# A change to a kernel

A Trainium2 kernel in Tile for eight cores. Each change is traced through the code before it is run; then its result is given, and at the end why.

## The inputs

From the reference program:

~~~python
kernel_name = 'mk_adaln_d1_jaxref_r8_79fd5a'
_drawn_inputs = setup_float32
def setup_float32(seed: int=0):
    np.random.seed(seed)
    _w = jnp.asarray
    def _L0_attn_setup():
        import jax, jax.numpy as jnp
        import numpy as np
        B, S, E = (2, 256, 128)
        H, W_SIZE = (16, 128)
        D = E // H
        key = jax.random.key(0)
        ks = jax.random.split(key, 7)
        std = 1.0 / np.sqrt(E)
        return {'x': jax.random.normal(ks[0], (B, S, E), dtype=jnp.float32), 'Wq': jax.random.normal(ks[1], (E, E), dtype=jnp.float32) * std, 'bq': jax.random.normal(ks[2], (E,), dtype=jnp.float32) * std, 'Wk': jax.random.normal(ks[3], (E, E), dtype=jnp.float32) * std, 'bk': jax.random.normal(ks[4], (E,), dtype=jnp.float32) * std, 'Wv': jax.random.normal(ks[5], (E, E), dtype=jnp.float32) * std, 'bv': jax.random.normal(ks[6], (E,), dtype=jnp.float32) * std}
    _L0_attn_in = _L0_attn_setup()
    def _L0_ffn_setup():
        import jax, jax.numpy as jnp
        import numpy as np
        D_MODEL = 128
        N_EXPERTS = 8
        TOP_K = 2
        FFN_HIDDEN = 4 * D_MODEL
        key = jax.random.key(0)
        ks = jax.random.split(key, 6)
        def xavier(k, shape):
            fan_in, fan_out = (shape[-2], shape[-1])
            lim = jnp.sqrt(6.0 / (fan_in + fan_out))
            return jax.random.uniform(k, shape, jnp.float32, -lim, lim)
        x = jax.random.normal(ks[0], (4, 256, D_MODEL), jnp.float32)
        w_gate = xavier(ks[1], (N_EXPERTS, D_MODEL))
        W1 = xavier(ks[2], (N_EXPERTS, D_MODEL, FFN_HIDDEN))
        b1 = jnp.zeros((N_EXPERTS, FFN_HIDDEN), jnp.float32)
        W2 = xavier(ks[3], (N_EXPERTS, FFN_HIDDEN, D_MODEL))
        b2 = jnp.zeros((N_EXPERTS, D_MODEL), jnp.float32)
        return {'x': x, 'w_gate': w_gate, 'W1': W1, 'b1': b1, 'W2': W2, 'b2': b2}
    _L0_ffn_in = _L0_ffn_setup()
    _L0_c = _w((lambda *s: np.random.randn(*s).astype(np.float32) * 0.05)(32, 128))
    _L0_wmod = _w((lambda *s: np.random.randn(*s).astype(np.float32) * 0.05)(128, 6 * 128) * 128 ** (-0.5))
    _d = {'L0_attn_x': _L0_attn_in['x'], 'L0_attn_Wq': _L0_attn_in['Wq'], 'L0_attn_bq': _L0_attn_in['bq'], 'L0_attn_Wk': _L0_attn_in['Wk'], 'L0_attn_bk': _L0_attn_in['bk'], 'L0_attn_Wv': _L0_attn_in['Wv'], 'L0_attn_bv': _L0_attn_in['bv'], 'L0_ffn_w_gate': _L0_ffn_in['w_gate'], 'L0_ffn_W1': _L0_ffn_in['W1'], 'L0_ffn_b1': _L0_ffn_in['b1'], 'L0_ffn_W2': _L0_ffn_in['W2'], 'L0_ffn_b2': _L0_ffn_in['b2'], 'L0_c': _L0_c, 'L0_wmod': _L0_wmod}
    _x0 = _d['L0_attn_x']
    _d['L0_attn_x'] = jax.random.normal(jax.random.fold_in(jax.random.key(0), 1), (32, 256, 128), dtype=_x0.dtype)
    del _x0
    return _d
def setup_float32(seed=0):
    import zlib
    import numpy as np
    out = dict(_drawn_inputs(seed))
    spreads = {'L0_ffn_b1': (0.0, 0.764), 'L0_ffn_b2': (0.0, 0.611)}
    factors = {'L0_attn_bq': 8.0, 'L0_attn_bk': 8.0, 'L0_attn_bv': 8.0}
    for name, (base, spread) in spreads.items():
        noise = np.random.default_rng([zlib.crc32(name.encode()), seed]).standard_normal(out[name].shape)
        drawn = base * np.exp(spread * noise) if base else spread * noise
        out[name] = jnp.asarray(drawn.astype(out[name].dtype))
    for name, factor in factors.items():
        out[name] = (out[name] * factor).astype(out[name].dtype)
    return out
def setup_inputs():
    return {k: jnp.asarray(v).astype(jnp.bfloat16) for k, v in setup_float32(0).items()}
~~~

## The kernel

This version passes the check below.

~~~python
import concourse.bass as bass
from concourse import mybir
from concourse.bass import MemoryType
F32 = mybir.dt.float32
BF16 = mybir.dt.bfloat16
I32 = mybir.dt.int32
ALU = mybir.AluOpType
ACTF = mybir.ActivationFunctionType
ENG = mybir.EngineType
AXX = mybir.AxisListType.X
NB = 4
S = 256
E = 128
H = 16
D = 8
NX = 8
HC = 4
SCALE = float(D) ** -0.5
LIMIT = 128
def input_shard_spec():
    shard = ("core_a", "core_b", "hbm")
    return {"L0_attn_x": (shard, None, None), "L0_c": (shard, None)}
def kernel(tc, ins, outs):
    nc = tc.nc
    x, out = ins["L0_attn_x"], outs[0]
    with (
        tc.sbuf_pool(name="const", bufs=1) as cp,
        tc.sbuf_pool(name="work", bufs=2) as wp,
        tc.sbuf_pool(name="probs", bufs=7) as pp,
        tc.sbuf_pool(name="gel", bufs=10) as gp,
        tc.psum_pool(name="ps_s", bufs=3) as ps_s,
        tc.psum_pool(name="ps_o", bufs=1) as ps_o,
        tc.psum_pool(name="ps_t", bufs=1) as ps_t,
    ):
        xn = cp.tile([128, 2, NB, E], BF16, name="xn")
        xr = cp.tile([128, NB, 2, E], BF16, name="xr")
        c_sb = cp.tile([NB, E], BF16, name="c_sb")
        wq_sb = cp.tile([128, 3, E], BF16, name="wq_sb")
        wmod_sb = cp.tile([128, 6, E], BF16, name="wmod_sb")
        w1_sb = cp.tile([128, NX, 512], BF16, name="w1_sb")
        w2_sb = cp.tile([128, NX * HC, E], BF16, name="w2_sb")
        b1_sb = cp.tile([NX * HC, 128], BF16, name="b1_sb")
        b2_sb = cp.tile([NX, E], BF16, name="b2_sb")
        wg_sb = cp.tile([NX, E], BF16, name="wg_sb")
        b16 = cp.tile([16, 3, D], BF16, name="b16")
        xv = x.rearrange("b (i p) e -> i p b e", p=128)
        nc.sync.dma_start(out=xn[:, 0], in_=xv[0])
        nc.scalar.dma_start(out=c_sb[:], in_=ins["L0_c"][:, :])
        nc.scalar.dma_start(out=wmod_sb[:], in_=ins["L0_wmod"].rearrange("k (n e) -> k n e", n=6))
        for i, n in ((1, "k"), (0, "q"), (2, "v")):
            nc.sync.dma_start(out=b16[:, i, :], in_=ins["L0_attn_b" + n].rearrange("(g d) -> g d", d=D))
            nc.sync.dma_start(out=wq_sb[:, i, :], in_=ins["L0_attn_W" + n][:, :])
        nc.sync.dma_start(out=xn[:, 1], in_=xv[1])
        nc.sync.dma_start(out=xr[:], in_=x.rearrange("b (p r) e -> p b r e", r=2))
        nc.sync.dma_start(out=wg_sb[:], in_=ins["L0_ffn_w_gate"][:, :])
        nc.sync.dma_start(out=b1_sb[:], in_=ins["L0_ffn_b1"].rearrange("e (h p) -> (e h) p", p=128))
        nc.sync.dma_start(out=b2_sb[:], in_=ins["L0_ffn_b2"][:, :])
        nc.sync.dma_start(out=w1_sb[:], in_=ins["L0_ffn_W1"].rearrange("e d h -> d e h"))
        nc.sync.dma_start(out=w2_sb[:], in_=ins["L0_ffn_W2"].rearrange("e (h p) d -> p (e h) d", p=128))
        ident = cp.tile([128, 128], BF16, name="ident")
        nc.gpsimd.memset(ident[:], 0.0)
        nc.gpsimd.affine_select(out=ident[:], in_=ident[:], pattern=[[-1, 128]], compare_op=ALU.not_equal, fill=1.0, base=0, channel_multiplier=1)
        warm = cp.tile([128, 512], BF16, name="warm")
        nc.vector.memset(warm[:], 0.0)
        scr = cp.tile([128, 1], F32, name="scr")
        nc.scalar.activation(scr[:], warm[:, 0:1], ACTF.Exp)
        wpad = cp.tile([128, 3, 16, 32], BF16, name="wpad")
        nc.vector.memset(wpad[:], 0.0)
        bpad = cp.tile([16, 3, 4, 32], BF16, name="bpad")
        nc.vector.memset(bpad[:], 0.0)
        e16 = cp.tile([16, 16, 64], BF16, name="e16")
        nc.vector.memset(e16[:], 0.0)
        nc.gpsimd.affine_select(out=e16[:], in_=e16[:], pattern=[[-1, 16], [0, 64]], compare_op=ALU.not_equal, fill=1.0, base=0, channel_multiplier=1)
        half8 = cp.tile([128, 8], F32, name="half8")
        nc.vector.memset(half8[:], -0.5)
        ones1 = cp.tile([128, 1], BF16, name="ones1")
        nc.vector.memset(ones1[:], 1.0)
        vT = cp.tile([128, S, H], BF16, name="vT")
        qT = cp.tile([128, S, H], BF16, name="qT")
        kT = cp.tile([128, S, H], BF16, name="kT")
        v_sb = cp.tile([128, NB, H, 2, 9], BF16, name="v_sb")
        m01 = cp.tile([128, 2, S], F32, name="m01")
        ms = tc.manual_schedule(engines={ENG.PE, ENG.Activation, ENG.DVE, ENG.Pool})
        ms.__enter__()
        in_s = [True]
        def tps(dtype=F32, shape=(128, 512), name="t"):
            if in_s[0]:
                return ps_s.tile(list(shape), dtype, name=name, tag="s")
            return ps_t.tile(list(shape), dtype, name=name, tag="t")
        def dummy(n, ap):
            for _ in range(n):
                nc.tensor.matmul(ap, warm[:, 0:128], warm[:], start=True, stop=True)
        warm_ps = ps_o.tile([128, 512], F32, name="warm_ps", tag="o")
        dummy(5, warm_ps[:])
        pc = tps(BF16, (128, 8), name="p_c")
        nc.tensor.transpose(pc[:, 0:NB], c_sb[:], ident[0:NB, 0:NB])
        th_ = cp.tile([128, NB], F32, name="th_")
        nc.scalar.activation(th_[:], pc[:, 0:NB], ACTF.Tanh, scale=0.5)
        silu2 = cp.tile([128, NB], BF16, name="silu2")
        def stats2(srcs, tag):
            n = len(srcs)
            st = wp.tile([128, n, 6], F32, name="st", tag="st" + tag)
            mv = wp.tile([128, n, 2], F32, name="mv", tag="mv" + tag)
            rs = wp.tile([128, n], F32, name="rs", tag="rs" + tag)
            for i, s in enumerate(srcs):
                nc.vector.bn_stats(st[:, i, :], s)
            for i in range(n):
                nc.vector.bn_aggr(mv[:, i, :], st[:, i, :])
            nc.vector.tensor_scalar(rs[:], mv[:, :, 1], 1e-5, None, ALU.add)
            return mv, rs
        def rsqrt(rs):
            n = rs.shape[1]
            nc.gpsimd.tensor_tensor(rs[:], rs[:], half8[:, 0:n], ALU.pow)
        def weight_T(i):
            p = tps(BF16, (128, 128), name="p_w")
            nc.tensor.transpose(p[:], wq_sb[:, i, :], ident[:])
            return p
        pk = weight_T(1)
        nc.scalar.copy(wpad[:, 1, :, 0:D], pk[:].rearrange("p (g d) -> p g d", d=D))
        pq = weight_T(0)
        nc.scalar.copy(wpad[:, 0, :, 0:D], pq[:].rearrange("p (g d) -> p g d", d=D))
        dummy(2, warm_ps[:])
        ln0 = []
        for k in range(2):
            ln0.append(stats2([xn[:, 0, b, :] for b in (2 * k, 2 * k + 1)], "a%d" % k))
            rsqrt(ln0[k][1])
            if k == 0:
                nc.vector.scalar_tensor_tensor(silu2[:], th_[:], 1.0, pc[:, 0:NB], ALU.add, ALU.mult)
        pm = tps(F32, (128, 6, NB), name="pm")
        for n in range(6):
            nc.tensor.matmul(pm[:, n, :], wmod_sb[:, n, :], silu2[:], start=True, stop=True)
        dummy(2, warm_ps[:])
        mod = cp.tile([128, 6, NB], F32, name="mod")
        bsp = cp.tile([128, 3, 16], F32, name="bsp")
        def bias_pad(i):
            nc.vector.tensor_copy(bpad[:, i, :, 0:D], b16[:, i, :][:, None, :].to_broadcast([16, 4, D]))
        def bias_setup():
            pbs = tps(F32, (128, 3, 16), name="p_bs")
            for i in (0, 1, 2):
                nc.tensor.matmul(pbs[:, i, :], bpad[:, i].rearrange("g c d -> g (c d)"), ident[0:16, 0:16], start=True, stop=True)
            nc.vector.tensor_copy(bsp[:], pbs[:])
        def late_consts():
            nc.gpsimd.memset(v_sb[:, :, :, :, 8:9], 1.0)
            nc.gpsimd.memset(m01[:], 1.0)
            nc.gpsimd.affine_select(out=m01[:], in_=m01[:], pattern=[[-1, 2], [1, S]], compare_op=ALU.is_ge, fill=0.0, base=128, channel_multiplier=-2)
            nc.gpsimd.affine_select(out=m01[:], in_=m01[:], pattern=[[1, 2], [-1, S]], compare_op=ALU.is_gt, fill=0.0, base=128, channel_multiplier=2)
        hT = cp.tile([128, NB, S], BF16, name="hT")
        def ln1_z(th, k, mv, rs):
            z = wp.tile([128, 2, E], BF16, name="z1", tag="z1%d" % k)
            for i in range(2):
                nc.vector.tensor_scalar(z[:, i, :], xn[:, th, 2 * k + i, :], mv[:, i, 0:1], rs[:, i : i + 1], ALU.subtract, ALU.mult)
            return z
        def ln1_T(z):
            p = tps(BF16, (128, 2, 128), name="p_z")
            for i in range(2):
                nc.tensor.transpose(p[:, i, :], z[:, i, :], ident[:])
            return p
        def ln1_evac(th, k, p, act):
            for i in range(2):
                b = 2 * k + i
                dst = hT[:, b, th * 128 : th * 128 + 128]
                if act:
                    nc.scalar.activation(dst, p[:, i, :], ACTF.Identity, scale=mod[:, 1, b : b + 1], bias=mod[:, 0, b : b + 1])
                else:
                    nc.vector.tensor_scalar(dst, p[:, i, :], mod[:, 1, b : b + 1], mod[:, 0, b : b + 1], ALU.mult, ALU.add)
        bias_pad(1)
        z0 = ln1_z(0, 0, *ln0[0])
        nc.vector.tensor_scalar(mod[:], pm[:], 0.5, None, ALU.mult)
        nc.vector.tensor_scalar(mod[:, 1::3, :], mod[:, 1::3, :], 1.0, None, ALU.add)
        bias_pad(0)
        bias_pad(2)
        z1 = ln1_z(0, 1, *ln0[1])
        in_s[0] = False
        pk0 = [ps_t.tile([128, 8, 64], F32, name="p_k0", tag="t"), ps_o.tile([128, 8, 64], F32, name="p_k1", tag="o")]
        in_s[0] = True
        QKV = (qT, kT, vT)
        def spread_mm(p, i, tq, gh, first):
            for gi in range(8):
                for c in range(NB):
                    nc.tensor.matmul(p[32 * c : 32 * c + 32, gi, :], wpad[:, i, gh * 8 + gi, :], hT[:, c, tq * 64 : tq * 64 + 64], start=first, stop=first or gi == 7)
        def bias_mm(p, i, gh):
            for c in range(NB):
                nc.tensor.matmul(p[32 * c : 32 * c + 32].rearrange("p g t -> p (g t)"), bpad[:, i, c, :], e16[:, gh * 8 : gh * 8 + 8, :].rearrange("p g t -> p (g t)"), start=True, stop=False)
        def spread_out(p, i, tq, gh, eng):
            dst = QKV[i][:, tq * 64 : tq * 64 + 64, gh * 8 : gh * 8 + 8].rearrange("p t g -> p g t")
            if eng == "a":
                nc.scalar.copy(dst, p)
            else:
                nc.vector.tensor_tensor(dst, p, bsp[:, i, gh * 8 : gh * 8 + 8][:, :, None].to_broadcast([128, 8, 64]), ALU.add)
        def spread(i, tq, gh, eng="v"):
            p = tps(F32, (128, 8, 64), name="p_sp")
            if eng == "a":
                bias_mm(p, i, gh)
            spread_mm(p, i, tq, gh, eng != "a")
            spread_out(p[:], i, tq, gh, eng)
        def v_heads(tq):
            pv = tps(F32, (128, 256), name="p_v")
            for k in range(8):
                h, jb = tq * 4 + k // 2, k % 2
                nc.tensor.matmul(
                    pv[:, k * 32 : (k + 1) * 32],
                    vT[:, h * 16 + jb * 8 : h * 16 + jb * 8 + 8, :].rearrange("p t g -> p (t g)"),
                    ident[:].rearrange("p (c x) -> p c x", c=4)[:, :, 0:8],
                    start=True, stop=True,
                )
            nc.vector.tensor_copy(
                v_sb[:, :, tq * 4 : tq * 4 + 4, :, 0:8].rearrange("p c h j d -> p c (h j) d"),
                pv[:].rearrange("p (k c d) -> p c k d", c=4, d=8),
            )
        at = cp.tile([128, NB, 2, E], F32, name="at")
        recs = cp.tile([128, 4, 32], F32, name="recs")
        x1 = cp.tile([128, NB, 2, E], F32, name="x1")
        h2T = cp.tile([128, NB, S], BF16, name="h2T")
        cw = cp.tile([128, NB, 2, NX], F32, name="cw")
        gates = cp.tile([128, 2, NB, E], F32, name="gates")
        qv = qT[:].rearrange("p t g -> p (t g)")
        kv = kT[:].rearrange("p t g -> p (t g)")
        one_reg = nc.gpsimd.to_reg(1.0)
        units = [(pr, 0, h) for h in range(8) for pr in range(2)] + [(pr, 1, h) for pr in range(2) for h in range(8, 16)]
        st_ps, st_P, st_o, st_post = {}, {}, {}, []
        def emit_qk(us, warmer=0):
            for u in us:
                st_ps[u] = ps_s.tile([128, 2, 2, S], F32, name="s_ps", tag="s")
            if warmer:
                nc.tensor.matmul(st_ps[us[0]][:].rearrange("p a b c -> p (a b c)")[:, 0:warmer], warm[:, 0:128], warm[:, 0:warmer], start=True, stop=True)
            for jb in range(2):
                for u in us:
                    pr, th, h = units[u]
                    for ci in range(2):
                        c = pr * 2 + ci
                        nc.tensor.matmul(
                            st_ps[u][:, ci, jb, :],
                            kv[32 * c : 32 * c + 32, h * 256 + jb * 128 : h * 256 + jb * 128 + 128],
                            qv[32 * c : 32 * c + 32, h * 256 : h * 256 + 256],
                            start=True, stop=True,
                        )
        def emit_exp(u):
            P = pp.tile([128, 2, 2, S], BF16, name="P")
            st_P[u] = P
            nc.scalar.activation(P[:], st_ps.pop(u)[:], ACTF.Exp, scale=SCALE)
            nc.gpsimd.affine_select(out=P[:, :, 0, 128:256], in_=P[:, :, 0, 128:256], pattern=[[0, 2], [-1, 128]], compare_op=ALU.is_ge, fill=one_reg, base=0, channel_multiplier=1)
            nc.gpsimd.affine_select(out=P[:, :, 1, 0:128], in_=P[:, :, 1, 0:128], pattern=[[0, 2], [1, 128]], compare_op=ALU.is_gt, fill=one_reg, base=0, channel_multiplier=-1)
        def group_of(u):
            pr, th, h = units[u]
            return h // 4 if th == 0 else 2 + pr
        def emit_pv(u):
            pr, th, h = units[u]
            g = group_of(u)
            if u == 0 or group_of(u - 1) != g:
                o = ps_o.tile([128, 288], F32, name="o_ps", tag="o")
                st_o[g] = o[:].rearrange("p (x h d) -> p x h d", x=8 if th == 0 else 4, d=9)
            o = st_o[g]
            hh = h % 4 if th == 0 else h % 8
            P = st_P.pop(u)
            Pv = P[:].rearrange("p c j (i r) -> p c j r i", r=2)
            for ci in range(2):
                for r in range(2):
                    x = 4 * (pr if th == 0 else 0) + 2 * ci + r
                    for jb in range(2):
                        nc.tensor.matmul(o[:, x, hh, :], Pv[:, ci, jb, r, :], v_sb[:, pr * 2 + ci, h, jb, :], start=(jb == 0), stop=(jb == 1))
            if u + 1 == len(units) or group_of(u + 1) != g:
                n, nh = (8, 4) if th == 0 else (4, 8)
                rec = recs[:, g].rearrange("p (x h) -> p x h", x=n)
                nc.vector.reciprocal(rec, o[:, :, :, 8])
                cols = slice(g * 32, g * 32 + 32) if th == 0 else slice(64, 128)
                bs = slice(0, 4) if th == 0 else slice(2 * pr, 2 * pr + 2)
                nc.vector.tensor_tensor(
                    at[:, bs, :, cols].rearrange("p c r (h d) -> p (c r) h d", d=D),
                    o[:, :, :, 0:8], rec[:, :, :, None].to_broadcast([128, n, nh, D]), ALU.mult)
                residual(bs, cols)
        def residual(bs, cols):
            n, nb = cols.stop - cols.start, bs.stop - bs.start
            nc.vector.tensor_tensor(x1[:, bs, :, cols], at[:, bs, :, cols], gates[:, 0, bs, cols][:, :, None, :].to_broadcast([128, nb, 2, n]), ALU.mult)
            nc.vector.tensor_tensor(x1[:, bs, :, cols], x1[:, bs, :, cols], xr[:, bs, :, cols], ALU.add)
        def guard(dst):
            rv = recs[:].rearrange("p g x -> p (g x)")
            g1 = wp.tile([128, 128], F32, name="g1_")
            nc.vector.tensor_scalar(g1[:], rv, 1e-30, None, ALU.is_ge)
            g2 = wp.tile([128, 128], F32, name="g2_")
            nc.vector.scalar_tensor_tensor(g2[:], rv, 1e20, g1[:], ALU.is_le, ALU.mult)
            nc.vector.tensor_reduce(dst, g2[:], AXX, ALU.min)
        def safe_attention():
            with tc.For_i(0, H, 1) as h:
                qs = wp.tile([128, S], BF16, name="qs")
                nc.vector.tensor_copy(qs[:], qv[:, bass.ds(h * 256, 256)])
                ks = wp.tile([128, S], BF16, name="ks")
                nc.vector.tensor_copy(ks[:], kv[:, bass.ds(h * 256, 256)])
                vs = wp.tile([128, NB, 1, 2, 9], BF16, name="vs")
                nc.vector.tensor_copy(vs[:], v_sb[:, :, bass.ds(h, 1), :, :])
                for c in range(NB):
                    s = tps(F32, (128, 2, S), name="f_s")
                    for r in range(2):
                        nc.tensor.matmul(s[:, r, :], qs[32 * c : 32 * c + D, r::2], ks[32 * c : 32 * c + D, :], start=True, stop=True)
                    sm = wp.tile([128, 2, S], F32, name="f_sm")
                    nc.vector.tensor_tensor(sm[:], s[:], m01[:], ALU.mult)
                    nm = wp.tile([128, 2], F32, name="f_nm")
                    nc.vector.reduce_max(nm[:], sm[:], axis=AXX)
                    nc.vector.tensor_scalar(nm[:], nm[:], -SCALE, None, ALU.mult)
                    Pf = wp.tile([128, 2, S], BF16, name="f_P")
                    for r in range(2):
                        nc.scalar.activation(Pf[:, r, :], sm[:, r, :], ACTF.Exp, bias=nm[:, r : r + 1], scale=SCALE)
                    pt = tps(BF16, (128, 2, 2, 128), name="f_pt")
                    for r in range(2):
                        for jb in range(2):
                            nc.tensor.transpose(pt[:, r, jb, :], Pf[:, r, jb * 128 : jb * 128 + 128], ident[:])
                    PT = wp.tile([128, 2, 2, 128], BF16, name="f_PT")
                    nc.vector.tensor_copy(PT[:], pt[:])
                    po = tps(F32, (128, 2, 16), name="f_o")
                    for r in range(2):
                        for jb in range(2):
                            nc.tensor.matmul(po[:, r, 0:9], PT[:, r, jb, :], vs[:, c, 0, jb, :], start=(jb == 0), stop=(jb == 1))
                    fr = wp.tile([128, 2, 1], F32, name="f_r")
                    nc.vector.reciprocal(fr[:], po[:, :, 8:9])
                    nc.vector.tensor_tensor(at[:, c, :, bass.ds(h * 8, 8)], po[:, :, 0:8], fr[:].to_broadcast([128, 2, D]), ALU.mult)
        def post(pr):
            cs = (2 * pr, 2 * pr + 1)
            tiles = [(c, r) for c in cs for r in range(2)]
            mv, rs = stats2([x1[:, c, r, :] for c, r in tiles], "b")
            yield
            rsqrt(rs)
            yield
            z = wp.tile([128, 4, E], BF16, name="z2", tag="z2")
            for i, (c, r) in enumerate(tiles):
                nc.vector.tensor_scalar(z[:, i, :], x1[:, c, r, :], mv[:, i, 0:1], rs[:, i : i + 1], ALU.subtract, ALU.mult)
            yield
            p = tps(BF16, (128, 4, 128), name="p_z2")
            for i in range(4):
                nc.tensor.transpose(p[:, i, :], z[:, i, :], ident[:])
            for i, c in enumerate(cs):
                nc.vector.tensor_scalar(h2T[:, c, :], p[:, 2 * i : 2 * i + 2].rearrange("p a b -> p (a b)"), mod[:, 4, c : c + 1], mod[:, 3, c : c + 1], ALU.mult, ALU.add)
            yield
            pl = tps(F32, (128, 4, NX), name="p_l")
            for i, (c, r) in enumerate(tiles):
                nc.tensor.matmul(pl[:, i, :], h2T[:, c, r * 128 : (r + 1) * 128], wgT[:], start=True, stop=True)
            lg = wp.tile([128, 4, NX], F32, name="lg")
            nc.vector.tensor_copy(lg[:], pl[:])
            m8 = wp.tile([128, 4, 8], F32, name="m8")
            for i in range(4):
                nc.vector.max(m8[:, i, :], lg[:, i, :])
            sh4 = [128, 4, NX]
            df = wp.tile(sh4, F32, name="df")
            nc.vector.tensor_tensor(df[:], lg[:], m8[:, :, 0:1].to_broadcast(sh4), ALU.subtract)
            sel = wp.tile(sh4, F32, name="sel")
            nc.vector.tensor_tensor(sel[:], lg[:], m8[:, :, 1:2].to_broadcast(sh4), ALU.is_ge)
            yield
            tt = wp.tile(sh4, F32, name="tt")
            nc.scalar.activation(tt[:], df[:], ACTF.Tanh, scale=0.5)
            yield
            den = wp.tile(sh4, F32, name="den")
            nc.vector.tensor_scalar(den[:], tt[:], -1.0, 1.0, ALU.mult, ALU.add)
            nc.vector.reciprocal(den[:], den[:])
            ex = wp.tile(sh4, F32, name="ex")
            nc.vector.scalar_tensor_tensor(ex[:], tt[:], 1.0, den[:], ALU.add, ALU.mult)
            sm = wp.tile([128, 4, 1], F32, name="sm")
            nc.vector.reduce_sum(sm[:], ex[:], axis=AXX)
            nc.vector.reciprocal(sm[:], sm[:])
            nc.vector.tensor_tensor(ex[:], ex[:], sel[:], ALU.mult)
            nc.vector.tensor_tensor(cw[:, cs[0] : cs[1] + 1].rearrange("p a r e -> p (a r) e"), ex[:], sm[:].to_broadcast(sh4), ALU.mult)
            yield
        smal = cp.tile([128, 64], F32, name="smal")
        wgT = cp.tile([128, NX], BF16, name="wgT")
        b1T = smal[:, 0:32]
        def small_T():
            p = tps(BF16, (128, 64), name="p_sm")
            nc.tensor.transpose(p[:, 0:32], b1_sb[:], ident[0:32, 0:32])
            nc.tensor.transpose(p[:, 32:40], wg_sb[:], ident[0:NX, 0:NX])
            nc.vector.tensor_copy(smal[:, 0:40], p[:, 0:40])
            nc.vector.tensor_copy(wgT[:], smal[:, 32:40])
        def gate_rows():
            g2 = mod[:, 2::3, :]
            sg = cp.tile([128, 2, NB], F32, name="g_sg")
            nc.vector.tensor_scalar(sg[:], g2, 0.0, 0.5, ALU.is_ge, ALU.subtract)
            ab = cp.tile([128, 2, NB], F32, name="g_ab")
            nc.vector.tensor_tensor(ab[:], g2, sg[:], ALU.mult)
            gc = cp.tile([128, 2, NB], F32, name="g_c")
            nc.vector.tensor_scalar(ab[:], ab[:], 4.0, 0.5, ALU.mult, ALU.max)
            nc.vector.tensor_tensor(gc[:], ab[:], sg[:], ALU.mult)
            hi = cp.tile([128, 2, NB], BF16, name="g_hi")
            nc.vector.tensor_copy(hi[:], gc[:])
            lo = cp.tile([128, 2, NB], BF16, name="g_lo")
            nc.vector.tensor_tensor(lo[:], gc[:], hi[:], ALU.subtract)
            yield
            for i in range(2):
                for hb in range(2):
                    p = tps(F32, (128, 2, 128), name="p_gt")
                    for b in range(2):
                        for k, part in enumerate((hi, lo)):
                            nc.tensor.matmul(p[:, b, :], part[:, i, 2 * hb + b : 2 * hb + b + 1].to_broadcast([128, 128]), ident[:], start=(k == 0), stop=(k == 1))
                    nc.vector.tensor_copy(gates[:, i, 2 * hb : 2 * hb + 2], p[:])
                    yield
        vdone = set()
        def vh(tq):
            v_heads(tq)
            vdone.add(tq)
        def ln_th1():
            stats = [stats2([xn[:, 1, b, :] for b in (2 * k, 2 * k + 1)], "a%d" % k) for k in range(2)]
            yield
            for _, rs in stats:
                rsqrt(rs)
            yield
            zs = [ln1_z(1, k, *stats[k]) for k in range(2)]
            yield
            for k in range(2):
                ln1_evac(1, k, ln1_T(zs[k]), False)
            yield
        def pair(i, tq):
            def f():
                for gh in range(2):
                    spread(i, tq, gh)
            return f
        l1, gr = ln_th1(), gate_rows()
        bg = {
            0: [lambda: vh(0), lambda: spread(0, 1, 0)],
            1: [],
            2: [lambda: spread(0, 1, 1), lambda: next(l1)],
            3: [lambda: next(l1)],
            4: [lambda: spread(2, 1, 0), lambda: next(gr)],
            5: [lambda: next(l1)],
            6: [lambda: spread(2, 1, 1), lambda: next(gr)],
            7: [lambda: next(l1)],
            8: [lambda: vh(1), lambda: next(gr)],
            9: [lambda: spread(1, 2, 0)],
            10: [lambda: spread(1, 2, 1)],
            11: [lambda: spread(0, 2, 0)],
            12: [lambda: spread(0, 2, 1)],
            13: [lambda: spread(1, 3, 0)],
            14: [lambda: spread(1, 3, 1)],
            15: [lambda: spread(0, 3, 0)],
            16: [lambda: spread(0, 3, 1)],
            17: [lambda: spread(2, 2, 0)],
            18: [lambda: spread(2, 2, 1)],
            19: [lambda: vh(2), lambda: spread(2, 3, 0)],
            20: [lambda: spread(2, 3, 1)],
            21: [small_T],
            22: [lambda: vh(3)],
            23: [lambda: next(gr)],
            24: [lambda: next(gr)],
        }
        NC0 = 4 * E + 2
        obs = [cp.tile([128, NC0 if hf == 0 else 4 * E], BF16, name="ob%d" % hf) for hf in range(2)]
        everys = [cp.tile([128, 8, NC0 if hf == 0 else 4 * E], BF16, name="every%d" % hf) for hf in range(2)]
        nc.gpsimd.memset(obs[0][:, 4 * E : NC0], 1.0)
        accs, pys, gs_of, phs = {}, {}, {}, {}
        def ffn_bias(half):
            cwb = wp.tile([128, 4, NX], BF16, name="cwb")
            nc.vector.tensor_copy(cwb[:], cw[:, 2 * half : 2 * half + 2].rearrange("p a r e -> p (a r) e"))
            pcw = tps(BF16, (128, 512), name="p_cw")
            for t in range(4):
                nc.tensor.transpose(pcw[0:NX, t * 128 : (t + 1) * 128], cwb[:, t, :], ident[:])
            cwT = wp.tile([NX, 512], BF16, name="cwT")
            nc.vector.tensor_copy(cwT[:], pcw[0:NX, :])
            yield
            pb = tps(F32, (128, 4, E), name="p_b")
            for t in range(4):
                nc.tensor.matmul(pb[:, t, :], cwT[:, t * 128 : (t + 1) * 128], b2_sb[:], start=True, stop=True)
            nc.vector.tensor_tensor(accs[half][:], accs[half][:], pb[:], ALU.add)
            yield
        def g1(half, e, hp):
            rhs = h2T[:, 2 * half : 2 * half + 2, :].rearrange("p a b -> p (a b)")
            ph = ps_s.tile([128, 2, 512], F32, name="p_h", tag="s")
            phs[(half, e, hp)] = ph
            for k in range(2):
                hc = hp * 2 + k
                nc.tensor.matmul(ph[:, k, :], w1_sb[:, e, hc * 128 : (hc + 1) * 128], rhs, start=True, stop=True)
        def gelu(half, e, hp):
            ph = phs.pop((half, e, hp))
            for k in range(2):
                hc = hp * 2 + k
                g = gp.tile([128, 512], BF16, name="g")
                nc.scalar.activation(g[:], ph[:, k, :], ACTF.Gelu, bias=b1T[:, e * HC + hc : e * HC + hc + 1])
                gs_of.setdefault((half, e), []).append(g)
        def g2(half, e, part):
            pool, tag = ((ps_o, "o"), (ps_t, "t"))[part]
            py, gs = pool.tile([128, 2, E], F32, name="p_y", tag=tag), gs_of[(half, e)]
            if e == 0 and part == 0:
                accs[half] = wp.tile([128, 4, E], F32, name="acc")
            acc = accs[half]
            for t in (2 * part, 2 * part + 1):
                for hc in range(HC):
                    nc.tensor.matmul(py[:, t % 2, :], gs[hc][:, t * 128 : (t + 1) * 128], w2_sb[:, e * HC + hc, :], start=(hc == 0), stop=(hc == HC - 1))
            for t in (2 * part, 2 * part + 1):
                wcol = cw[:, 2 * half + t // 2, t % 2, e : e + 1]
                if e == 0:
                    nc.vector.tensor_scalar(acc[:, t, :], py[:, t % 2, :], wcol, None, ALU.mult)
                else:
                    nc.vector.scalar_tensor_tensor(acc[:, t, :], py[:, t % 2, :], wcol, acc[:, t, :], ALU.mult, ALU.add)
        def finish_half(half):
            acc = accs[half]
            for bi in range(2):
                av = acc[:, 2 * bi : 2 * bi + 2, :]
                nc.vector.tensor_tensor(av, av, gates[:, 1, half * 2 + bi, :][:, None, :].to_broadcast([128, 2, E]), ALU.mult)
                nc.vector.tensor_tensor(obs[half][:, bi * 256 : bi * 256 + 256].rearrange("p (r e) -> p r e", r=2), av, x1[:, half * 2 + bi], ALU.add)
        ov = out.rearrange("(k h b) (p r) e -> h p k b r e", k=8, h=2, r=2)
        def gather(half):
            ev, iv = everys[half][:], obs[half][:]
            with tc.collective(replica_groups=[list(range(8))], shared_outs=[ev], sems=1) as cc:
                (recv,) = cc.sems
                cc.remote_dma_broadcast_einops(ev, iv, remote_sem=recv, repeat="R p f -> S p R f")
                cc.wait_inc(recv, 16, acquire=[ev])
            for b in range(2):
                nc.sync.dma_start(out=ov[half][:, :, b].rearrange("p k r e -> p k (r e)"), in_=everys[half][:, :, b * 256 : b * 256 + 256])
        bias_mm(pk0[0], 1, 0)
        bias_mm(pk0[1], 1, 1)
        pz = ln1_T(z0)
        ln1_evac(0, 0, pz, True)
        pz = ln1_T(z1)
        ln1_evac(0, 1, pz, False)
        bias_setup()
        for gh in range(2):
            spread_mm(pk0[gh], 1, 0, gh, False)
            spread_out(pk0[gh][:], 1, 0, gh, "a")
            pq0 = ps_s.tile([128, 8, 64], F32, name="p_q0", tag="s")
            spread_mm(pq0, 0, 0, gh, True)
            spread_out(pq0[:], 0, 0, gh, "v")
        late_consts()
        pvw = weight_T(2)
        nc.scalar.copy(wpad[:, 2, :, 0:D], pvw[:].rearrange("p (g d) -> p g d", d=D))
        in_s[0] = False
        spread(1, 1, 0, "a")
        emit_qk((0, 1))
        spread(2, 0, 0)
        spread(2, 0, 1)
        spread(1, 1, 1, "a")
        NU = len(units)
        pvn = 0
        def pv_upto(lim):
            nonlocal pvn
            while pvn <= lim and units[pvn][2] // 4 in vdone:
                emit_pv(pvn)
                pvn += 1
        for u in range(NU):
            emit_exp(u)
            if u < 15:
                if u % 2 == 1:
                    emit_qk((u + 1, u + 2))
            elif u == 15:
                emit_qk((16,))
                emit_qk((17,))
            elif u + 2 < NU:
                emit_qk((u + 2,), 256 if u >= 28 else 0)
            if u < 17:
                if u % 2 == 1:
                    pv_upto(u - 2)
            elif u == 24:
                pv_upto(23)
            else:
                pv_upto(u - 2)
            for f in bg.get(u, ()):
                f()
            if u >= 26:
                if not st_post:
                    st_post.append(post(0))
                next(st_post[0], None)
        while pvn < NU:
            emit_pv(pvn)
            pvn += 1
        in_s[0] = True
        guard(obs[0][:, 4 * E : 4 * E + 1])
        b0, b1, post1 = ffn_bias(0), ffn_bias(1), post(1)
        halfsteps = [(half, e, hp) for half in range(2) for e in range(NX) for hp in range(2)]
        g1(*halfsteps[0])
        pend = []
        for k, (half, e, hp) in enumerate(halfsteps):
            gelu(half, e, hp)
            if k + 1 < len(halfsteps):
                g1(*halfsteps[k + 1])
            if k < 3:
                next(st_post[0], None)
            if k >= 2:
                ph, pe, _ = halfsteps[k - 2]
                g2(ph, pe, hp)
                if pe == NX - 1 and hp == 1:
                    finish_half(ph)
                    gather(ph)
            if 3 <= k:
                next(b0, None)
            if 3 <= k:
                next(post1, None)
            if 20 <= k:
                next(b1, None)
            if k == 30:
                ok8 = wp.tile([128, 1], BF16, name="ok8")
                nc.vector.tensor_reduce(ok8[:], everys[0][:, :, 4 * E], AXX, ALU.min)
                pg = tps(F32, (128, 8), name="p_g")
                nc.tensor.matmul(pg[0:1, 0:1], ok8[:], ones1[:], start=True, stop=True)
                fl = wp.tile([1, 1], I32, name="fl")
                nc.vector.tensor_copy(fl[:], pg[0:1, 0:1])
        g2(1, NX - 1, 0)
        g2(1, NX - 1, 1)
        finish_half(1)
        ms.__exit__(None, None, None)
        gather(1)
        good = nc.values_load(fl[:], min_val=0, max_val=128)
        with tc.If(good < LIMIT):
            safe_attention()
            for pr in range(2):
                residual(slice(2 * pr, 2 * pr + 2), slice(0, E))
                for _ in post(pr):
                    pass
            for half in range(2):
                for e in range(NX):
                    gs_of.pop((half, e), None)
                    for hp in range(2):
                        g1(half, e, hp)
                        gelu(half, e, hp)
                    for part in range(2):
                        g2(half, e, part)
                for _ in ffn_bias(half):
                    pass
                finish_half(half)
                gather(half)
~~~

## The check

Each version is built for the chip and then run in the instruction-level simulator with its race detector on. The run must end, and the outputs must be finite and agree with the reference within bounds. A version can fail by a data race, a semaphore race, a deadlock, NaN or inf, wrong values, a read of memory that it has not written, or a refusal by the build. The simulator fills memory that was never written with NaN and refuses most reads of bytes that still belong to an earlier tile. Tile gives a tile its slot at its first write; tiles of one tag take their slots in the order in which the code first writes them, while other ready work may be reordered; a deadlock over slots is found when the kernel is built.

## Change 1, to the kernel above

~~~diff
--- before.py
+++ after.py
@@ -115,11 +115,12 @@
             p = tps(BF16, (128, 128), name="p_w")
             nc.tensor.transpose(p[:], wq_sb[:, i, :], ident[:])
             return p
+        dummy(1, warm_ps[:])
         pk = weight_T(1)
         nc.scalar.copy(wpad[:, 1, :, 0:D], pk[:].rearrange("p (g d) -> p g d", d=D))
         pq = weight_T(0)
         nc.scalar.copy(wpad[:, 0, :, 0:D], pq[:].rearrange("p (g d) -> p g d", d=D))
-        dummy(2, warm_ps[:])
+        dummy(3, warm_ps[:])
         ln0 = []
         for k in range(2):
             ln0.append(stats2([xn[:, 0, b, :] for b in (2 * k, 2 * k + 1)], "a%d" % k))
@@ -129,7 +130,7 @@
         pm = tps(F32, (128, 6, NB), name="pm")
         for n in range(6):
             nc.tensor.matmul(pm[:, n, :], wmod_sb[:, n, :], silu2[:], start=True, stop=True)
-        dummy(2, warm_ps[:])
+        dummy(1, warm_ps[:])
         mod = cp.tile([128, 6, NB], F32, name="mod")
         bsp = cp.tile([128, 3, 16], F32, name="bsp")
         def bias_pad(i):
@@ -171,6 +172,8 @@
         bias_pad(2)
         z1 = ln1_z(0, 1, *ln0[1])
         in_s[0] = False
+        warm_alt = ps_s.tile([128, 512], F32, name="warm_alt", tag="s")
+        dummy(2, warm_alt[:])
         pk0 = [ps_t.tile([128, 8, 64], F32, name="p_k0", tag="t"), ps_o.tile([128, 8, 64], F32, name="p_k1", tag="o")]
         in_s[0] = True
         QKV = (qT, kT, vT)
@@ -410,29 +413,29 @@
             return f
         l1, gr = ln_th1(), gate_rows()
         bg = {
-            0: [lambda: vh(0), lambda: spread(0, 1, 0)],
-            1: [],
-            2: [lambda: spread(0, 1, 1), lambda: next(l1)],
+            0: [lambda: spread(2, 0, 1), lambda: next(l1)],
+            1: [lambda: vh(0), lambda: next(l1)],
+            2: [lambda: next(l1), lambda: spread(0, 1, 0)],
             3: [lambda: next(l1)],
-            4: [lambda: spread(2, 1, 0), lambda: next(gr)],
-            5: [lambda: next(l1)],
-            6: [lambda: spread(2, 1, 1), lambda: next(gr)],
-            7: [lambda: next(l1)],
-            8: [lambda: vh(1), lambda: next(gr)],
-            9: [lambda: spread(1, 2, 0)],
-            10: [lambda: spread(1, 2, 1)],
-            11: [lambda: spread(0, 2, 0)],
-            12: [lambda: spread(0, 2, 1)],
-            13: [lambda: spread(1, 3, 0)],
-            14: [lambda: spread(1, 3, 1)],
-            15: [lambda: spread(0, 3, 0)],
-            16: [lambda: spread(0, 3, 1)],
-            17: [lambda: spread(2, 2, 0)],
-            18: [lambda: spread(2, 2, 1)],
-            19: [lambda: vh(2), lambda: spread(2, 3, 0)],
+            4: [lambda: spread(0, 1, 1)],
+            5: [lambda: spread(2, 1, 0), lambda: next(gr)],
+            6: [lambda: spread(2, 1, 1)],
+            7: [lambda: vh(1), lambda: next(gr)],
+            8: [lambda: next(gr), lambda: spread(1, 2, 0)],
+            9: [lambda: spread(1, 2, 1)],
+            10: [lambda: spread(0, 2, 0)],
+            11: [lambda: spread(0, 2, 1)],
+            12: [lambda: spread(1, 3, 0)],
+            13: [lambda: spread(1, 3, 1)],
+            14: [lambda: spread(0, 3, 0)],
+            15: [lambda: spread(0, 3, 1)],
+            16: [lambda: spread(2, 2, 0)],
+            17: [lambda: spread(2, 2, 1)],
+            18: [lambda: vh(2)],
+            19: [lambda: spread(2, 3, 0)],
             20: [lambda: spread(2, 3, 1)],
-            21: [small_T],
-            22: [lambda: vh(3)],
+            21: [lambda: vh(3)],
+            22: [small_T],
             23: [lambda: next(gr)],
             24: [lambda: next(gr)],
         }
@@ -499,28 +502,32 @@
                 cc.wait_inc(recv, 16, acquire=[ev])
             for b in range(2):
                 nc.sync.dma_start(out=ov[half][:, :, b].rearrange("p k r e -> p k (r e)"), in_=everys[half][:, :, b * 256 : b * 256 + 256])
-        bias_mm(pk0[0], 1, 0)
-        bias_mm(pk0[1], 1, 1)
+        for gh in range(2):
+            bias_mm(pk0[gh], 1, gh)
         pz = ln1_T(z0)
+        dummy(1, warm_alt[:])
         ln1_evac(0, 0, pz, True)
         pz = ln1_T(z1)
+        dummy(2, warm_alt[:])
         ln1_evac(0, 1, pz, False)
         bias_setup()
+        pvw = weight_T(2)
+        nc.scalar.copy(wpad[:, 2, :, 0:D], pvw[:].rearrange("p (g d) -> p g d", d=D))
         for gh in range(2):
             spread_mm(pk0[gh], 1, 0, gh, False)
             spread_out(pk0[gh][:], 1, 0, gh, "a")
             pq0 = ps_s.tile([128, 8, 64], F32, name="p_q0", tag="s")
             spread_mm(pq0, 0, 0, gh, True)
             spread_out(pq0[:], 0, 0, gh, "v")
+        spread(2, 0, 0)
         late_consts()
-        pvw = weight_T(2)
-        nc.scalar.copy(wpad[:, 2, :, 0:D], pvw[:].rearrange("p (g d) -> p g d", d=D))
         in_s[0] = False
         spread(1, 1, 0, "a")
         emit_qk((0, 1))
-        spread(2, 0, 0)
-        spread(2, 0, 1)
-        spread(1, 1, 1, "a")
+        pk1 = ps_o.tile([128, 8, 64], F32, name="p_k1", tag="o")
+        bias_mm(pk1, 1, 1)
+        spread_mm(pk1, 1, 1, 1, False)
+        spread_out(pk1[:], 1, 1, 1, "a")
         NU = len(units)
         pvn = 0
         def pv_upto(lim):
@@ -532,12 +539,12 @@
             emit_exp(u)
             if u < 15:
                 if u % 2 == 1:
-                    emit_qk((u + 1, u + 2))
+                    emit_qk((u + 1, u + 2), 512)
             elif u == 15:
                 emit_qk((16,))
                 emit_qk((17,))
             elif u + 2 < NU:
-                emit_qk((u + 2,), 256 if u >= 28 else 0)
+                emit_qk((u + 2,), 512)
             if u < 17:
                 if u % 2 == 1:
                     pv_upto(u - 2)
~~~

### Trace

1. The hunks in the diff's order.
 a. `dummy(1, warm_ps[:])` is added before `weight_T(1)`; the later counts go 2 to 3 and 2 to 1. These are PE writes to the "o" bank.
 b. New `warm_alt`, [128, 512] F32, pool `ps_s`, tag "s", with two dummies.
 c. The `bg` table: `spread`, `vh`, `next(l1)`, `next(gr)` and `small_T` move between units; `spread(2, 0, 1)` joins it.
 d. The prologue: dummies on `warm_alt` between the transposes; `weight_T(2)` and `spread(2, 0, 0)` move up, onto tag "s"; `late_consts()` comes after them.
 e. `spread(1, 1, 1, "a")` becomes `pk1`, tag "o".
 f. `emit_qk` gets warmer 512 for the pairs in the unit loop and for every single after unit 17.

2. Hunk a. Does any `warm_ps` write come after the next "o" tile is first written? That tile is `pk0[1]`, first written by `bias_mm(pk0[gh], 1, gh)`. Every `dummy(..., warm_ps[:])` stands before it. `warm` is memset before the schedule begins. Closed.

3. Hunk b, slots. `ps_s` has three slots of 4096 bytes (sized by `s_ps`), two banks each; `ps_o` and `ps_t` take one bank each, 8 in all, so no bank is added. First writes of tag "s": pc, pk, pq, pm, warm_alt, p_z(z0), p_z(z1), p_bs, pvw, p_q0, p_q0, p_sp, st_ps 0, st_ps 1.
 warm_alt is a long-lived one. Can p_z(z1) starve while it is held? Slots then: warm_alt live, p_z(z0) waiting for its ACT evacuation, and pm's slot. pm's only reader is `nc.vector.tensor_scalar(mod[:], pm[:], 0.5, ...)`, written above, and it waits on nothing later. pc ended at the `silu2` line, pk and pq at their copies. So a slot is free. warm_alt's last write is the dummy after `ln1_T(z1)`, before p_bs. All release edges point backwards in the written order, so no cycle forms.

4. Do the warm_alt writes damage anything? The matmul has start and stop set and writes 512 fp32 columns, one bank. The Trainium skill's PSUM page says such a start clears bits only in the bank it writes, on the quadrants written. p_z tiles and `pk0` lie in other banks, so the bits that `bias_mm` set in `pk0` survive until `spread_mm(pk0[gh], 1, 0, gh, False)` accumulates.

5. Hunk d. `pvw` needs `wq_sb[:, 2]`, which its own DMA writes; PE merely waits longer. `spread(2, 0, 0)` reads `wpad[:, 2]` (copied just above), `hT[:, c, 0:64]` (both th=0 evacuations are above) and `bsp[:, 2]` (from `bias_setup`, above). It runs with `in_s[0]` True, so tag "s"; p_q0 tiles before it are read by DVE at once. `late_consts` fills `v_sb[..., 8:9]` on Pool; its first reader is `emit_pv(0)` at u=3. Closed.

6. Hunk e. Is "o" free for `pk1`? The former occupant `pk0[1]` was last read by `spread_out(pk0[gh][:], 1, 0, gh, "a")`, gh=1, earlier. `pk1`'s last read is its ACT copy, before `emit_exp(0)`; the next "o" tile is `o_ps` at u=3. The sequence `bias_mm` with start, then `spread_mm(..., False)`, is what `spread` does for "a": indices i=1, tq=1, gh=1 match. `kT` for t 64..127, g 8..15 is therefore written, and the new name collides with no later read.

7. Hunk c, v and q chains. Head h reads t from 16h to 16h+15, so tq = h // 4.
 - vT tq 0: gh 0 in the prologue, gh 1 at u=0; `vh(0)` at u=1; first PV at u=3 (`pv_upto(1)`).
 - q tq 1: u=2 and u=4; k tq 1 in the prologue; unit 8 (h=4) is scored at u=7.
 - v tq 1: u=5, 6; `vh(1)` at u=7; PV of unit 8 at u=11.
 - k, q tq 2: u=8 to 11; unit 16 (h=8) is scored at u=15.
 - k, q tq 3: u=12 to 15; unit 20 (h=12) is scored at u=18.
 - v tq 2: u=16, 17, `vh(2)` 18. At u=18 `pv_upto(16)` stops on `vdone`; at u=19 it emits 16 and 17.
 - v tq 3: u=19, 20, `vh(3)` 21; unit 20's PV comes at u=22.
 Live P tiles at u=19 are 16 to 19, four of seven; around u=24 they are 22 to 24. No exp waits on a PV written after it.

8. Generators. `ln_th1` has four steps, called at u=0, 1, 2, 3; the last writes `hT[:, b, 128:256]`, first read at u=8. Its two p_z tiles share the single "t" bank, each evacuated before the next transpose. `gate_rows` has five steps, called at 5, 7, 8, 23, 24. Is `gates[:, 0]` complete before group 0's `residual`? Batches 0,1 are written at u=7, batches 2,3 at u=8; unit 7's PV is at u=9, where `pv_upto` runs after bg[8]. Complete. `small_T` at 22 fills `wgT`, whose first reader is the fifth step of `post(0)` at u=30. Closed.

9. Hunk f. The view `"p a b c -> p (a b c)"` has 1024 fp32 columns; `0:512` is 2048 bytes, exactly the ci=0 bank. Does a zero remain in a score? The loops write ci=0 with jb=0 and jb=1, 256 columns each, start set, so every warmed column is overwritten before `emit_exp` reads it. PE writes land in issue order, by the skill's PSUM page.
 Different row tiles of one tiling mode into one bank and quadrant are the exception. The warmer spans all 128 rows and the scores 32, so the two differ in tiling mode; ci=0's scores use rows 32c for one c, and ci=1 goes to the other bank, so no two different row tiles of one tiling mode meet.

10. Slots under the pair warmer. At u=1, tiles 0 and 1 have exps already written; unit 2 takes the third slot, unit 3 waits for exp(0). At u=13 units 14 and 15 behave alike; at u=16 unit 18 waits for exp(15) at most. The warmer makes the first write of `us[0]`, keeping the order. No other "s" tile is written in the loop, since `in_s[0]` is False.

11. Weighing. The riskiest new access is the 512-column warmer over a live score bank; the ci=0 matmuls for jb=0 and jb=1 close it by rewriting all 512 columns. Next is warm_alt's long hold of a slot, closed by pm's early reader. No fault remains, so the forecast is that the run ends with agreeing outputs.

Verdict before the run: it passes the check (chance of passing: 90 in 100).

### Result

The version passed the check.

## Why change 1 passed

A near version deadlocked:

~~~text
concourse.bass_interp.DeadlockException: Deadlock detected!
Tile p_k0_236 (needed by I-253, InstMatmult from kernel.py::186) is waiting for a slot of tag 't' of pool 'ps_t' (bufs=1); all of that tag's slots are held by warm_alt_233.
If the tiles on a line above must be live at the same time, raise bufs= for their tag or give some of them another tag.
Core 0, ins I-254, InstMatmult from kernel.py::186 deadlocked waiting for instruction I-253, InstMatmult from kernel.py::186 to start in instruction I-254
Core 0, ins I-255, InstMatmult from kernel.py::186 deadlocked waiting for instruction I-253, InstMatmult from kernel.py::186 to start in instruction I-255
[cut]
~~~

From that version to this one:

~~~diff
--- before.py
+++ after.py
@@ -173,5 +173,5 @@
         z1 = ln1_z(0, 1, *ln0[1])
         in_s[0] = False
-        warm_alt = tps(name="warm_alt")
+        warm_alt = ps_s.tile([128, 512], F32, name="warm_alt", tag="s")
         dummy(2, warm_alt[:])
         pk0 = [ps_t.tile([128, 8, 64], F32, name="p_k0", tag="t"), ps_o.tile([128, 8, 64], F32, name="p_k1", tag="o")]
~~~

The version could most easily have broken at the slot of `warm_alt`. That tile is first written by `dummy(2, warm_alt[:])`, before `bias_mm(pk0[gh], 1, gh)` with gh=0 first writes `p_k0`, and it is written again after that by `dummy(1, warm_alt[:])` and a second `dummy(2, warm_alt[:])`. It therefore stays live across the first write of `p_k0`.

The line that keeps this right is `warm_alt = ps_s.tile([128, 512], F32, name="warm_alt", tag="s")`: tag "s" has `bufs=3`, while `p_k0` has tag "t" of `ps_t`, with `bufs=1`. The two tiles never compete. While `warm_alt` is live, the two transposed tiles take the other slots of tag "s"; `pm`, an earlier holder, is read by `nc.vector.tensor_scalar(mod[:], pm[:], 0.5, None, ALU.mult)`, written above.

The near version had `warm_alt = tps(name="warm_alt")` right after `in_s[0] = False`, and `tps` then returns tag "t". Its message says that `p_k0_236`, needed by matmul I-253 (line 186, counted from the hunk, is the matmul in `bias_mm`), waits for a slot held by `warm_alt_233`. That slot is freed only after the later dummies, which PE issues after the waiting matmul. The rule, that a single slot stays held until the last access of its tile, comes from the message and the code's `bufs=1`.

The trace in hindsight. The forecast was right. Step 3 decided it: it places `warm_alt` in tag "s", counts the three slots while it is live, finds `pm`'s early reader, and puts the last dummy before `p_bs`. The near version's message bears out that this held slot was the weak point; step 3 did not mention that tag "t" would have collided with `p_k0`. No step that the verdict rests on is false; step 1d is loose, since `weight_T(2)` was on tag "s" before the change too, and only `spread(2, 0, 0)` moved there from tag "t". The result settles that the build and the simulator meet no slot cycle and that the outputs agree with the 512-column warmer of step 9 in place; its behaviour on the chip is not run.

To carry over. When a scratch PSUM tile is added to warm the PE and is written again later, check which tag it gets under the current `in_s[0]`, and, if that tag has one slot, that no other tile of the same tag is first written between its first and last write.
